# A change to a kernel

A Trainium2 kernel in Tile. Each change is traced through the code before it is run; then its result is given, and at the end why.

## The inputs

The reference program's inputs, by name, type and shape:

~~~text
L0_attn_x: float32 [2, 2048, 256]
L0_attn_qkv_w: float32 [256, 768]
L0_attn_qkv_b: float32 [768]
L0_attn_out_w: float32 [256, 256]
L0_attn_out_b: float32 [256]
L0_ffn_g1: float32 [256]
L0_ffn_be1: float32 [256]
L0_ffn_mix_w: float32 [256, 256]
L0_ffn_mix_b: float32 [256]
L0_ffn_g2: float32 [256]
L0_ffn_be2: float32 [256]
L0_ffn_router_w: float32 [256, 8]
L0_ffn_w1: float32 [8, 256, 1024]
L0_ffn_b1: float32 [8, 1024]
L0_ffn_w2: float32 [8, 1024, 256]
L0_ffn_b2: float32 [8, 256]
~~~

## The kernel

This version passes the check below. Parts that the changes do not touch are left out, as marked.

~~~python
from contextlib import ExitStack
from heapq import heappop, heappush
import concourse.bass as bass
import concourse.tile as tile
from concourse import mybir
from concourse._compat import with_exitstack
from concourse.masks import make_identity
F32 = mybir.dt.float32
F32R = mybir.dt.float32r
I32 = mybir.dt.int32
AF = mybir.ActivationFunctionType
ALU = mybir.AluOpType
AX = mybir.AxisListType
PSUM = bass.MemoryType.PSUM
P = 128
B, S, D = 2, 2048, 256
H, HD = 16, 16
G = 4
F, E = 1024, 8
NTB = B * S // 512
TPB = S // 512
NFC = F // P
# ... lines 23 to 29 stand in the diff
ROW_BV, ROW_OB, ROW_G1, ROW_BE1, ROW_MB = range(5)
COL_BQK, COL_BSW, COL_G2, COL_BE2, COL_B1 = 0, 8, 16, 18, 20
N_COLS = COL_B1 + E * NFC
CST_COS, CST_SIN, CST_ONE, CST_SEL, CST_REV = 0, 8, 16, 24, 28
N_CST = CST_REV + E
@with_exitstack
def seq_postln_kernel(
    ctx: ExitStack,
    tc: tile.TileContext,
    x: bass.AP,
    qkv_w: bass.AP,
# ... lines 41 to 51 left out
):
# ... lines 53 to 55 left out
    rows_col = rows.rearrange("(a c p) -> p a c", c=2, p=P)
    cp = ctx.enter_context(tc.tile_pool(name="cp", bufs=1))
    ident = cp.tile([P, P], F32, name="ident")
    make_identity(nc, ident)
    wide_rows = cp.tile([P, 2, D], F32, name="wide_rows")
    rows_sb = cp.tile([P, 5, 2], F32, name="rows_sb")
    cols_sb = cp.tile([P, N_COLS], F32, name="cols_sb")
    cst_sb = cp.tile([P, N_CST], F32, name="cst_sb")
    tri = cp.tile([P, P], F32, name="tri")
# ... lines 65 to 70 stand in the diff
    x_list = lp.tile([LIST, D + 2], F32, name="x_list")
    acc = lp.tile([B * S + P, D], F32, name="acc")
    accv = acc[0 : B * S].rearrange("(n i p) d -> n p i d", p=P, i=4)
    none = cp.tile([P, D + 2], F32, name="none")
    none_i = cp.tile([P, 1], I32, name="none_i")
    filled: list = []
    placed: list = []
    def wait_for(ins, others):
        for other in others:
            tc.add_manual_dep(
                ins,
                other.name,
# ... lines 83 to 89 stand in the diff
        nc.vector.tensor_scalar(
            r.bitcast(I32), q.bitcast(I32), -1.0, float(0x5F3759DF), ALU.mult, ALU.add
# ... lines 92 to 100 stand in the diff
        ps_sc = actx.enter_context(tc.tile_pool(name="ps_sc", bufs=4, space=PSUM))
        ps_mx = actx.enter_context(tc.tile_pool(name="ps_mx", bufs=3, space=PSUM))
        ps_av = actx.enter_context(tc.tile_pool(name="ps_av", bufs=1, space=PSUM))
        wqk = ap_.tile([P, 2, 2, H, HD], F32, name="wqk")
        wv = ap_.tile([P, 2, H, HD], F32, name="wv")
        ow = ap_.tile([P, 2, D], F32, name="ow")
        mixw = ap_.tile([P, 2, D], F32, name="mixw")
        rw = ap_.tile([P, 2, E], F32, name="rw")
        b2_sb = ap_.tile([E, D], F32, name="b2_sb")
        bqk = ap_.tile([P, 2, 2], F32, name="bqk")
        vt = [ap_.tile([P, 16, 17 * H + 16], F32, name=f"vt{b}", tag=f"vt{b}") for b in range(B)]
        mt = [ap_.tile([P, 4, P], F32, name=f"mt{i}", tag=f"mt{i}") for i in range(2)]
        sel = [ap_.tile([P, P], F32R, name=f"sel{i}", tag=f"sel{i}") for i in range(2)]
        x_in: dict = {}
        def load_x(b, tb):
            n = b * TPB + tb
            x_in[b, tb] = ap_.tile([P, 4, D], F32, name=f"x_in_{n}", tag="x4", bufs=3)
            nc.sync.dma_start(out=x_in[b, tb], in_=xv[n])
        with tc.tile_pool(name="wraw", bufs=1) as wp:
# ... lines 120 to 152 left out
            nc.gpsimd.tensor_copy(none[:, D : D + 1].bitcast(I32), none_i)
            nc.gpsimd.memset(tri, 1.0)
            nc.gpsimd.affine_select(
                out=tri,
                in_=tri,
                pattern=[[1, P]],
                compare_op=ALU.is_gt,
                fill=0.0,
                base=0,
                channel_multiplier=-1,
            )
# ... lines 164 to 169 stand in the diff
            t4 = wp.tile([P, 2, G], F32, name="t4")
            for s in range(2):
                nc.vector.tensor_mul(
# ... lines 173 to 182 left out
            with nc.allow_non_contiguous_dma(reason="the bias, from padded heads to dense ones"):
                for j in range(4):
                    for gl in range(2):
                        at = HD * (4 * gl + j)
# ... lines 187 to 192 left out
            for c in range(2):
                for s in range(2):
# ... lines 195 to 198 left out
                    ):
# ... lines 200 to 203 left out
                        nc.vector.tensor_tensor(dst, t1, t2, op)
                nc.vector.tensor_copy(wv[:, c], wr[:, c, :, 2, :])
            for p in range(2):
# ... lines 207 to 210 left out
                for at in (64 + 2 * p, 65 + 2 * p):
                    nc.vector.tensor_add(t5, t5, ident[:, at : at + 1])
                nc.vector.tensor_copy(sel[p], t5.to_broadcast([P, P]))
# ... lines 214 to 222 stand in the diff
        count = [0]
        def later(steps, fn, cost=0.0, urgent=False):
            count[0] += 1
            heappush(todo[0 if urgent else 1], (now[0] + steps, count[0], cost, fn))
        def work(budget):
            for heap in todo:
                while heap and heap[0][0] <= now[0] and budget > 0:
                    _, _, cost, fn = heappop(heap)
# ... lines 231 to 243 stand in the diff
        parts: dict = {}
        km: dict = {}
        qm: dict = {}
# ... lines 247 to 253 stand in the diff
                    ps[:, i * P : (i + 1) * P], x_in[b, tb][:, i, c * P : (c + 1) * P], ident
                )
            nc.scalar.copy(xT[b, tb][:, c, :], ps)
        def prep_qk(b, tb, s, hh, half):
            key = (b, tb, s, hh)
            if half == 0:
                parts[key] = [
                    ap_.tile([P, 512], F32, name=k, tag=k, bufs=n)
                    for k, n in (("full", 1), ("hi", 2), ("lo", 2))
                ]
            full, hi, lo = parts[key]
            at = slice(256 * half, 256 * half + 256)
            ps = bank("ps_qk", 256)
            for c in range(2):
                nc.tensor.matmul(
                    ps,
                    lhsT=wqk[:, c, s, 8 * hh : 8 * hh + 8, :].rearrange("p h d -> p (h d)"),
                    rhs=xT[b, tb][:, c, at],
                    start=(c == 0),
                    stop=(c == 1),
                )
            nc.scalar.activation(full[:, at], ps, AF.Identity, bias=bqk[:, s, hh : hh + 1])
            if half == 0:
                return
            del parts[key]
            nc.vector.tensor_single_scalar(
                hi.bitcast(I32), full.bitcast(I32), HIGH, ALU.bitwise_and
# ... lines 281 to 289 stand in the diff
            k = kt % 4
            for c in range(2):
                nc.tensor.matmul(
                    ps,
                    lhsT=xT[b, kt // 4][:, c, k * P : (k + 1) * P],
                    rhs=wv[:, c].rearrange("p h d -> p (h d)"),
                    start=(c == 0),
                    stop=(c == 1),
                )
            nc.scalar.copy(
                vt[b][:, kt, 0 : 17 * H].rearrange("p (h c) -> p h c", c=17)[:, :, 0:HD],
# ... lines 301 to 354 stand in the diff
            nc.vector.tensor_single_scalar(
                part(m.bitcast(I32), 0), nmv.bitcast(I32), HIGH, ALU.bitwise_and
            )
            nc.vector.tensor_tensor(part(m, 1), nmv, part(m, 0), ALU.subtract)
            def rows_of():
# ... lines 360 to 384 stand in the diff
                ex = ap_.tile([P, 512], F32, name="ex", tag="ex", bufs=8)
                nc.scalar.activation(ex, sc[j], AF.Exp, scale=0.25)
                out.append(ex)
# ... lines 388 to 398 stand in the diff
                    av[32 * h : 32 * h + 32, :],
                    lhsT=vt[b][:, kt, at : at + 32],
                    rhs=exs[h],
                    start=(kt == 0),
# ... lines 403 to 416 stand in the diff
                    nc.tensor.transpose(ps[:, i, :], avs[:, i * P : (i + 1) * P], ident)
                psv = ps.rearrange("p i (h c) -> p i h c", c=32)
                rd = ap_.tile([P, 4, 4], F32, name="rd", tag="rd", bufs=2)
                nc.vector.reciprocal(rd, psv[:, :, :, HD])
                nc.vector.tensor_tensor(
                    otok[b, qb][:, :, g * 64 : (g + 1) * 64].rearrange(
                        "p i (h d) -> p i h d", d=HD
                    ),
                    psv[:, :, :, 0:HD],
                    rd.unsqueeze(3).to_broadcast([P, 4, 4, HD]),
# ... lines 427 to 433 stand in the diff
            for i in range(4):
                nc.tensor.transpose(ps[:, i * P : (i + 1) * P], src(i, c), ident)
            if scale is None:
                nc.scalar.activation(dst[:, c, :], ps, AF.Identity, bias=bias(c))
            else:
                nc.scalar.activation(dst[:, c, :], ps, AF.Identity, bias=bias(c), scale=scale(c))
        def small(name, *shape):
# ... lines 441 to 451 stand in the diff
                    lambda c=c: turned(
                        lambda i, c: o[:, i, c * P : (c + 1) * P],
                        oT,
# ... lines 455 to 461 left out
            mv = small("mv1", 4, 2)
            def project(i):
                ps = bank("ps_p", D)
                for c in range(2):
                    nc.tensor.matmul(
                        ps,
                        lhsT=oT[:, c, i * P : (i + 1) * P],
                        rhs=ow[:, c, :],
                        start=(c == 0),
                        stop=(c == 1),
                    )
                nc.vector.tensor_add(xr[:, i, :], xr[:, i, :], ps)
                st = ap_.tile([P, 6], F32, name="st", tag="st", bufs=3)
# ... lines 475 to 488 stand in the diff
                nb = small("nb", 4)
                nc.vector.tensor_scalar_add(v[:, 0], mv[:, :, 1], EPS)
# ... lines 491 to 499 stand in the diff
                        xr[:, i, :],
                        AF.Identity,
                        bias=nb[:, i : i + 1],
# ... lines 503 to 509 stand in the diff
                        r1[:, i : i + 1],
# ... lines 511 to 517 stand in the diff
                        2 + c,
                        lambda c=c: turned(
                            lambda i, c: z[:, i, c * P : (c + 1) * P],
                            nT,
                            c,
                            lambda c: rows_sb[:, ROW_G1, c : c + 1],
                            lambda c: rows_sb[:, ROW_BE1, c : c + 1],
                            "ps_nT",
                        ),
# ... lines 527 to 533 stand in the diff
                    nc.tensor.matmul(
                        ps,
                        lhsT=nT[:, c, i * P : (i + 1) * P],
                        rhs=mixw[:, c, :],
                        start=(c == 0),
                        stop=(c == 1),
                    )
                nc.vector.tensor_add(x2[:, i, :], x2[:, i, :], ps)
# ... lines 542 to 561 stand in the diff
                        x2[:, i, :],
                        AF.Identity,
                        bias=nb[:, i : i + 1],
# ... lines 565 to 572 stand in the diff
                    later(
                        2 + c,
                        lambda c=c: turned(
                            lambda i, c: zx[:, 0, i, c * P : (c + 1) * P],
                            n2T,
# ... lines 578 to 584 left out
                later(5, logits, 1.0)
            lg, comb = small("lg", 4, E), small("comb", 4, E)
            def logits():
                ps = bank("ps_l", 4, E)
                for i in range(4):
                    for c in range(2):
                        nc.tensor.matmul(
                            ps[:, i, :],
                            lhsT=n2T[:, c, i * P : (i + 1) * P],
                            rhs=rw[:, c, :],
# ... lines 595 to 610 stand in the diff
                ps = bank("ps_b", 2, D)
                for i in range(2):
                    t = 2 * k + i
                    nc.tensor.matmul(
                        ps[:, i, :],
                        lhsT=cT[:, t * P : (t + 1) * P],
# ... lines 617 to 619 left out
                    )
                nc.vector.tensor_add(
                    xr[:, 2 * k : 2 * k + 2, :], xr[:, 2 * k : 2 * k + 2, :], ps
# ... lines 623 to 630 stand in the diff
                return t.unsqueeze(2).to_broadcast([P, NH, E])
            def first_max(src, one, tag):
                m, k = small(f"m{tag}", NH), small(f"k{tag}", NH)
                nc.vector.tensor_reduce(m, src, AX.X, ALU.max)
                nc.vector.tensor_tensor(one, src, wide(m), ALU.is_equal)
                nc.vector.tensor_mul(one, one, rev)
# ... lines 637 to 650 stand in the diff
                    nc.tensor.matmul(
                        before[:, k].rearrange("p i e -> p (i e)"),
                        lhsT=lhsT,
                        rhs=both.rearrange("p i e -> p (i e)"),
# ... lines 655 to 688 stand in the diff
                            in_=zx[:, k, i, :],
                            in_offset=None,
# ... lines 691 to 723 stand in the diff
            for c in range(2):
# ... lines 725 to 749 stand in the diff
        ET = mybir.EngineType
        with tc.manual_schedule(engines={ET.PE, ET.Activation, ET.DVE, ET.SP}):
            for t in range(AHEAD):
# ... lines 753 to 771 stand in the diff
                work(100.0)
    kp = ctx.enter_context(tc.tile_pool(name="ffn", bufs=1))
# ... lines 774 to 776 left out
    def one_row(name, *shape):
        return kp.tile([1, *shape], F32, name=name)
    cnt, tiles = one_row("cnt", E), one_row("tiles", E)
    nc.vector.tensor_copy(cnt, seen[0:1, :])
    NFULL = 2 * B * S // TILE // 2
    over = one_row("over", E, NFULL)
# ... lines 783 to 791 left out
    run = [one_row(f"run{k}", E) for k in range(2)]
# ... lines 793 to 801 left out
    past, held = one_row("past", NTILE, E), one_row("held", NTILE, E)
# ... lines 803 to 809 left out
    which, start = one_row("which", NTILE), one_row("start", NTILE)
# ... lines 811 to 824 left out
    b1v = cols[:, COL_B1:].rearrange("p (e k) -> e p k", e=E)
    def load_tile(t):
        e = nc.sync.value_load(which_i[0:1, t : t + 1], min_val=0, max_val=E - 1)
        at = nc.sync.value_load(
            start_i[0:1, t : t + 1], min_val=0, max_val=LIST // TILE - 1
        )
        xg = kp.tile([P, 2, D + 2], F32, name=f"xg_{t}", tag="xg", bufs=4)
        ins = nc.sync.dma_start(
# ... lines 833 to 839 stand in the diff
        nc.sync.dma_start(out=w1t, in_=w1v[bass.ds(e, 1)].rearrange("a p c f -> (a p) c f"))
        w2t = kp.tile([P, NFC, D], F32, name=f"w2_{t}", tag="w2", bufs=2)
        nc.sync.dma_start(out=w2t, in_=w2v[bass.ds(e, 1)].rearrange("a p k d -> (a p) k d"))
        return xg, b1, w1t, w2t
    def hidden(t, xg, b1, w1t):
        xT = kp.tile([P, 2, TILE], F32, name=f"xT_{t}", tag="xgT", bufs=2)
        ps = ps_t.tile([P, 2, TILE], F32, name="ps_x", tag="t")
# ... lines 847 to 873 left out
    def add_tile(t, xg, w2t, hT):
        for s in range(2):
# ... lines 876 to 886 left out
            nc.gpsimd.indirect_dma_start(
                out=acc,
                out_offset=bass.IndirectOffsetOnAxis(
# ... lines 890 to 892 left out
                in_offset=None,
                compute_op=ALU.add,
            )
    with tc.manual_schedule(engines={mybir.EngineType.SP}):
        loads = {t: load_tile(t) for t in range(2)}
        before = None
        for t in range(NTILE):
# ... lines 900 to 905 left out
            before = (t, xg, w2t, hT)
        add_tile(*before)
    for n in range(NTB):
        o = kp.tile([P, 4, D], F32, name=f"o_{n}", tag="o", bufs=4)
        nc.sync.dma_start(out=o, in_=accv[n])
        mv = kp.tile([P, 4, 2], F32, name="mv", tag="mvz", bufs=2)
        for i in range(4):
            st = kp.tile([P, 6], F32, name="st", tag="stz", bufs=4)
            nc.vector.bn_stats(st, o[:, i, :])
            nc.vector.bn_aggr(mv[:, i, :], st)
        v, r, q, nb = (
# ... lines 917 to 923 stand in the diff
                o[:, i, :],
                o[:, i, :],
                AF.Identity,
                bias=nb[:, i : i + 1],
# ... lines 928 to 930 left out
def _heads(vec):
    import numpy as np
    t = np.zeros((4, 32, G), vec.dtype)
    t[:, :HD, :] = vec.reshape(G, 4, HD).transpose(1, 2, 0)
    return t.reshape(P, G)
def kernel(**inputs):
# ... lines 937 to 941 left out
    qb = a["L0_attn_qkv_b"].reshape(H, 3, HD)
    rows = np.stack(
# ... lines 944 to 985 left out
    arrays, args = {}, []
    for name, v in given.items():
        v = np.ascontiguousarray(v)
        arrays[f"in_{name}"] = v
        args.append(
            nc.dram_tensor(f"in_{name}", v.shape, mybir.dt.from_np(v.dtype), kind="ExternalInput").ap()
        )
    args.append(nc.dram_tensor("out_0", (B * S, D), F32, kind="ExternalOutput").ap())
# ... lines 994 to 997 left out
~~~

## The check

Each version is built for the chip and then run in the instruction-level simulator with its race detector on. The run must end, and the outputs must be finite and agree with the reference within bounds. A version can fail by a data race, a semaphore race, a deadlock, NaN or inf, wrong values, a read of memory that it has not written, or a refusal by the build. The simulator fills memory that was never written with NaN and refuses most reads of bytes that still belong to an earlier tile. Tile gives a tile its slot at its first write; tiles of one tag take their slots in the order in which the code first writes them, while other ready work may be reordered; a deadlock over slots is found when the kernel is built.

## Change 1, to the kernel above

~~~diff
--- before.py
+++ after.py
@@ -23,7 +23,8 @@
 EPS = 1e-5
 TILE = 256
 NTILE = 2 * B * S // TILE + E - 1
-ROOM = B * S
+NAFTER = (512 + TILE) // P
+ROOM = B * S + TILE
 LIST = E * ROOM + (E - 1) * TILE
 BIG = 3.0e38
 HIGH = -4096
@@ -65,6 +66,8 @@
     ones = cp.tile([P, P], F32, name="ones")
     order_i = cp.tile([P, NTILE], I32, name="order_i")
     order = cp.tile([P, NTILE], F32, name="order")
+    after = cp.tile([P, E, NAFTER], F32, name="after")
+    base = cp.tile([P, E], F32, name="base")
     tok = cp.tile([P, NTB * 4], I32, name="tok")
     seen = cp.tile([P, E], F32, name="seen")
     lp = ctx.enter_context(tc.tile_pool(name="lists", bufs=1, space=bass.MemoryType.DRAM))
@@ -83,7 +86,14 @@
                 mybir.DependencyInfo(mybir.DependencyClass.Sync, mybir.DependencyReason.DATA),
                 reason="rows of the lists",
             )
-    def rsqrt(r, v, q):
+    def op_mul(eng, out, a, k, op, b):
+        if eng is nc.vector:
+            eng.scalar_tensor_tensor(out, a, k, b, op, ALU.mult)
+        else:
+            t = cp.tile(list(a.shape), F32, name="op_mul", tag=f"op_mul{a.shape[1:]}")
+            eng.tensor_single_scalar(t, a, k, op)
+            eng.tensor_mul(out, t, b)
+    def rsqrt(r, v, q, eng):
         nc.vector.tensor_single_scalar(
             q.bitcast(I32), v.bitcast(I32), 1, ALU.logical_shift_right
         )
@@ -92,9 +102,9 @@
         )
         nc.vector.tensor_scalar_mul(v, v, -0.5)
         for _ in range(3):
-            nc.vector.tensor_mul(q, r, r)
-            nc.vector.tensor_mul(q, q, v)
-            nc.vector.scalar_tensor_tensor(r, q, 1.5, r, ALU.add, ALU.mult)
+            eng.tensor_mul(q, r, r)
+            eng.tensor_mul(q, q, v)
+            op_mul(eng, r, q, 1.5, ALU.add, r)
     with ExitStack() as actx:
         ap_ = actx.enter_context(tc.tile_pool(name="attn", bufs=1))
         dp = actx.enter_context(tc.tile_pool(name="stacks", bufs=1, space=bass.MemoryType.DRAM))
@@ -164,6 +174,10 @@
             nc.gpsimd.memset(ones, 1.0)
             nc.gpsimd.iota(order_i, pattern=[[1, NTILE]], base=0, channel_multiplier=0)
             nc.gpsimd.tensor_copy(order, order_i)
+            nc.gpsimd.tensor_scalar_mul(base, order[:, 0:E], float(ROOM))
+            after_i = ap_.tile([P, E, NAFTER], I32, name="after_i", tag="after_i", bufs=1)
+            nc.gpsimd.iota(after_i, pattern=[[ROOM, E], [P, NAFTER]], base=0, channel_multiplier=1)
+            nc.gpsimd.tensor_copy(after, after_i)
             nc.gpsimd.iota(tok, pattern=[[P, NTB * 4]], base=0, channel_multiplier=1)
             nc.gpsimd.memset(seen, 0.0)
             t3 = wp.tile([P, 2, G], F32, name="t3")
@@ -214,9 +228,8 @@
             for c in range(2):
                 at = slice(c * P, (c + 1) * P)
                 nc.vector.tensor_add(mixw[:, c, at], mixw[:, c, at], ident)
-        units = [(b, g) for b in range(B) for g in range(G)]
-        NU = len(units)
-        NSTEP = NU * TPB * 16
+        visits = [(b, qb, g) for b in range(B) for qb in range(TPB) for g in range(G)]
+        NSTEP = len(visits) * 16
         AHEAD = 20
         now = [0]
         todo: list = [[], []]
@@ -231,13 +244,16 @@
                     fn()
                     budget -= cost
         held: set = set()
-        def holding(names, fn, *args):
-            if held & set(names):
-                later(1, lambda: holding(names, fn, *args))
+        def holding(name, fn, *args):
+            if name in held:
+                later(1, lambda: holding(name, fn, *args))
             else:
-                held.update(names)
+                held.add(name)
                 fn(*args)
+        leading = [True]
         def bank(name, *shape):
+            if leading[0]:
+                return ps_sc.tile([P, *shape], F32, name=name, tag="sc")
             return ps_mx.tile([P, *shape], F32, name=name, tag="mx")
         xT: dict = {}
         stack: dict = {}
@@ -247,7 +263,7 @@
         mrow: dict = {}
         def prep_x(b, tb, c):
             if c == 0:
-                xT[b, tb] = ap_.tile([P, 2, 512], F32, name=f"xT_{b}_{tb}", tag="xo", bufs=6)
+                xT[b, tb] = ap_.tile([P, 2, 512], F32, name=f"xT_{b}_{tb}", tag="xo", bufs=5)
             ps = bank("ps_x", 512)
             for i in range(4):
                 nc.tensor.transpose(
@@ -281,9 +297,10 @@
             )
             nc.gpsimd.tensor_sub(lo, full, hi)
             name = f"st_{b}_{tb}_{s}_{hh}"
-            t = dp.tile([4, P, 512], F32, name=name, tag=name)
-            for r, part in enumerate((hi, lo, hi, lo) if s == 0 else (hi, hi, lo, lo)):
-                nc.gpsimd.dma_start(out=t[r], in_=part)
+            stored = (hi, lo, hi) if s == 0 else (hi, lo)
+            t = dp.tile([8, len(stored), HD, 512], F32, name=name, tag=name)
+            for r, part in enumerate(stored):
+                nc.gpsimd.dma_start(out=t[:, r], in_=part)
             stack[key] = t
         def prep_v(b, kt):
             ps = bank("ps_v", D)
@@ -301,54 +318,60 @@
                 ps.rearrange("p (h d) -> p h d", d=HD),
             )
         def load_stack(dst, b, tb, s, g, pair):
-            t = stack[b, tb, s, g // 2].rearrange("r (h d) s -> h r d s", d=HD)
             for j in range(2):
-                nc.sync.dma_start(
-                    out=dst[64 * j : 64 * j + 64].bitcast(F32), in_=t[4 * (g % 2) + 2 * pair + j]
-                )
-        def load_k(u):
-            b, g = units[u]
-            km[u] = []
+                t = stack[b, tb, s, g // 2][4 * (g % 2) + 2 * pair + j]
+                rows_ = dst[64 * j : 64 * j + 64].bitcast(F32)
+                if s == 1:
+                    two = t.rearrange("r d s -> (r d) s").unsqueeze(0).to_broadcast([2, 32, 512])
+                    nc.sync.dma_start(out=rows_, in_=two)
+                    continue
+                for k in range(2):
+                    nc.sync.dma_start(out=rows_[32 * k : 32 * k + 32], in_=t[k : k + 2])
+        def load_k(w):
+            b, _, g = visits[w]
+            km[w] = [
+                ap_.tile([P, S], F32R, name=f"km_{w}_{pair}", tag=f"km{pair}", bufs=3)
+                for pair in range(2)
+            ]
+            for tb in range(TPB):
+                for pair in range(2):
+                    load_stack(km[w][pair][:, tb * 512 : (tb + 1) * 512], b, tb, 1, g, pair)
+        def load_q(w):
+            b, qb, g = visits[w]
+            qm[w] = []
             for pair in range(2):
-                t = ap_.tile([P, S], F32R, name=f"km_{u}_{pair}", tag=f"km{pair}", bufs=2)
-                for tb in range(TPB):
-                    load_stack(t[:, tb * 512 : (tb + 1) * 512], b, tb, 1, g, pair)
-                km[u].append(t)
-        def load_q(u, qb):
-            b, g = units[u]
-            qm[u, qb] = []
-            for pair in range(2):
-                t = ap_.tile([P, 512], F32R, name=f"qm_{u}_{qb}_{pair}", tag=f"qm{pair}", bufs=3)
+                t = ap_.tile([P, 512], F32R, name=f"qm_{w}_{pair}", tag=f"qm{pair}", bufs=3)
                 load_stack(t, b, qb, 0, g, pair)
-                qm[u, qb].append(t)
+                qm[w].append(t)
         pm: dict = {}
         def maxima(t, half):
             w, kt = divmod(t, 16)
-            u, qb = divmod(w, TPB)
             i = 2 * kt + half
             qt, kb, pair = i // 8, (i // 2) % 4, i % 2
+            if w == 0:
+                qt, kb = kb, qt
             if i == 0:
-                pm[u, qb] = ap_.tile([P, 4, 4, 4], F32, name=f"pm_{u}_{qb}", tag="pm", bufs=2)
+                pm[w] = ap_.tile([P, 4, 4, 4], F32, name=f"pm_{w}", tag="pm", bufs=2)
             ps = [bank("ps_mx", 512) for _ in range(2)]
             for j in range(2):
                 r = slice(64 * j, 64 * j + 64)
                 nc.tensor.matmul(
                     ps[j],
-                    lhsT=qm[u, qb][pair][r, qt * P : (qt + 1) * P],
-                    rhs=km[u][pair][r, kb * 512 : (kb + 1) * 512],
+                    lhsT=qm[w][pair][r, qt * P : (qt + 1) * P],
+                    rhs=km[w][pair][r, kb * 512 : (kb + 1) * 512],
                     start=True,
                     stop=True,
                 )
             for j in range(2):
                 nc.vector.tensor_reduce(
-                    pm[u, qb][:, qt, 2 * pair + j, kb : kb + 1], ps[j], AX.X, ALU.max
+                    pm[w][:, qt, 2 * pair + j, kb : kb + 1], ps[j], AX.X, ALU.max
                 )
             if i == 31:
-                maxima_done(u, qb)
-        def maxima_done(u, qb):
-            m = mt[qb % 2]
+                maxima_done(w)
+        def maxima_done(w):
+            m = mt[w % 2]
             nm = ap_.tile([P, 4, 4], F32, name="nm", tag="nm", bufs=2)
-            nc.vector.tensor_reduce(nm, pm.pop((u, qb)), AX.X, ALU.max, negate=True)
+            nc.vector.tensor_reduce(nm, pm.pop(w), AX.X, ALU.max, negate=True)
             def part(t, low):
                 return t.rearrange("p i (j k l) -> p i k j l", j=2, l=2)[:, :, 0:2, :, low]
             nmv = nm.rearrange("p i (k j) -> p i k j", j=2)
@@ -360,25 +383,25 @@
                 ps = bank("ps_m", 512)
                 for i in range(4):
                     nc.tensor.transpose(ps[:, i * P : (i + 1) * P], m[:, i, :], ident)
-                t = ap_.tile([P, 512], F32R, name=f"mrow_{u}_{qb}", tag="mrow", bufs=2)
+                t = ap_.tile([P, 512], F32R, name=f"mrow_{w}", tag="mrow", bufs=2)
                 nc.scalar.copy(t, ps)
-                mrow[u, qb] = t
-            later(1, rows_of, 0.5, urgent=True)
-        def scores(u, qb, kt, pair):
+                mrow[w] = t
+            later(2, rows_of, 0.5, urgent=True)
+        def scores(w, kt, pair):
             sc = [ps_sc.tile([P, 512], F32, name="ps_sc", tag="sc") for _ in range(2)]
             for j in range(2):
                 r = slice(64 * j, 64 * j + 64)
                 nc.tensor.matmul(
                     sc[j],
-                    lhsT=km[u][pair][r, kt * P : (kt + 1) * P],
-                    rhs=qm[u, qb][pair][r, :],
+                    lhsT=km[w][pair][r, kt * P : (kt + 1) * P],
+                    rhs=qm[w][pair][r, :],
                     start=True,
                     stop=False,
                 )
             for j in range(2):
                 r = slice(64 * j, 64 * j + 64)
                 nc.tensor.matmul(
-                    sc[j], lhsT=sel[pair][r, :], rhs=mrow[u, qb][r, :], start=False, stop=True
+                    sc[j], lhsT=sel[pair][r, :], rhs=mrow[w][r, :], start=False, stop=True
                 )
             out = []
             for j in range(2):
@@ -388,11 +411,11 @@
             return out
         av_of: dict = {}
         otok: dict = {}
-        def values(u, qb, kt, exs):
-            b, g = units[u]
+        def values(w, kt, exs):
+            b, _, g = visits[w]
             if kt == 0:
-                av_of[u, qb] = ps_av.tile([P, 512], F32, name=f"av_{u}_{qb}", tag="av")
-            av = av_of[u, qb]
+                av_of[w] = ps_av.tile([P, 512], F32, name=f"av_{w}", tag="av")
+            av = av_of[w]
             for h in range(4):
                 at = 17 * (4 * g + h)
                 nc.tensor.matmul(
@@ -403,14 +426,14 @@
                     stop=(kt == 15),
                 )
             if kt == 15:
-                attn_out(u, qb)
-        def attn_out(u, qb):
-            b, g = units[u]
-            av = av_of.pop((u, qb))
+                attn_out(w)
+        def attn_out(w):
+            b, qb, g = visits[w]
+            av = av_of.pop(w)
             avs = ap_.tile([P, 512], F32, name="avs", tag="avs", bufs=2)
             nc.scalar.copy(avs, av)
             if g == 0:
-                otok[b, qb] = ap_.tile([P, 4, D], F32, name=f"otok_{b}_{qb}", tag="xo", bufs=6)
+                otok[b, qb] = ap_.tile([P, 4, D], F32, name=f"otok_{b}_{qb}", tag="xo", bufs=5)
             def divide():
                 ps = bank("ps_o", 4, P)
                 for i in range(4):
@@ -427,7 +450,7 @@
                     ALU.mult,
                 )
                 if g == G - 1:
-                    later(1, lambda: holding(("oT", "mv1"), block, b, qb))
+                    later(1, lambda: holding("chain", block, b, qb))
             later(1, divide, 0.5, urgent=True)
         def turned(src, dst, c, scale, bias, name):
             ps = bank(name, 512)
@@ -441,11 +464,13 @@
             return ap_.tile([P, *shape], F32, name=name, tag=name, bufs=1)
         def block(b, qb):
             n = b * TPB + qb
+            eng = nc.gpsimd if n < NTB - 1 else nc.vector
+            pitch = 3 if n < NTB - 1 else 1
             o = otok.pop((b, qb))
             xr = ap_.tile([P, 4, D], F32, name=f"xr_{n}", tag="x4", bufs=3)
             nc.sync.dma_start(out=xr, in_=xv[n])
             nc.gpsimd.tensor_add(xr, xr, wide_rows[:, 0:1, :].to_broadcast([P, 4, D]))
-            oT = ap_.tile([P, 2, 512], F32, name=f"oT_{n}", tag="oT", bufs=1)
+            oT = ap_.tile([P, 2, 512], F32, name=f"oT_{n}", tag="fT", bufs=1)
             for c in range(2):
                 later(
                     c,
@@ -475,14 +500,13 @@
                 nc.vector.bn_stats(st, xr[:, i, :])
                 nc.vector.bn_aggr(mv[:, i, :], st)
                 if i == 3:
-                    held.discard("oT")
-                    later(1, lambda: holding(("z", "x2", "nT", "mv2"), norms, n, xr, mv))
+                    later(1, lambda: norms(n, xr, mv, eng, pitch))
             for i in range(4):
-                later(3 + i, lambda i=i: project(i), 1.0)
-        def norms(n, xr, mv):
-            z = ap_.tile([P, 4, D], F32, name=f"z_{n}", tag="z", bufs=1)
+                later(3 + pitch * i, lambda i=i: project(i), 1.0)
+        def norms(n, xr, mv, eng, pitch):
+            z = ap_.tile([P, 4, D], F32, name=f"z_{n}", tag="zx", bufs=1)
             x2 = ap_.tile([P, 4, D], F32, name=f"x2_{n}", tag="x2", bufs=1)
-            nT = ap_.tile([P, 2, 512], F32, name=f"nT_{n}", tag="nT", bufs=1)
+            nT = ap_.tile([P, 2, 512], F32, name=f"nT_{n}", tag="fT", bufs=1)
             mv2 = small("mv2", 4, 2)
             def normalize():
                 v, r, q = (small(k, 2, 4) for k in ("v12", "r12", "q12"))
@@ -491,9 +515,9 @@
                 nc.vector.tensor_scalar(
                     v[:, 1], mv[:, :, 1], 1.0 + EPS, EPS * EPS, ALU.mult, ALU.add
                 )
-                rsqrt(r, v, q)
+                rsqrt(r, v, q, eng)
                 r1, r2 = r[:, 0], r[:, 1]
-                nc.vector.scalar_tensor_tensor(nb, mv[:, :, 0], -1.0, r2, ALU.mult, ALU.mult)
+                op_mul(eng, nb, mv[:, :, 0], -1.0, ALU.mult, r2)
                 for i in range(4):
                     nc.scalar.activation(
                         z[:, i, :],
@@ -503,7 +527,7 @@
                         scale=r2[:, i : i + 1],
                     )
                 for i in range(4):
-                    nc.vector.tensor_scalar(
+                    eng.tensor_scalar(
                         xr[:, i, :],
                         xr[:, i, :],
                         mv[:, i, 0:1],
@@ -511,7 +535,6 @@
                         ALU.subtract,
                         ALU.mult,
                     )
-                held.discard("mv1")
                 nc.gpsimd.tensor_add(x2, xr, wide_rows[:, 1:2, :].to_broadcast([P, 4, D]))
                 for c in range(2):
                     later(
@@ -527,7 +550,7 @@
                         0.5,
                     )
                 for i in range(4):
-                    later(5 + i, lambda i=i: mix(i), 1.0)
+                    later(5 + pitch * i, lambda i=i: mix(i), 1.0)
             def mix(i):
                 ps = bank("ps_mix", D)
                 for c in range(2):
@@ -542,20 +565,17 @@
                 st = ap_.tile([P, 6], F32, name="st", tag="st", bufs=3)
                 nc.vector.bn_stats(st, x2[:, i, :])
                 nc.vector.bn_aggr(mv2[:, i, :], st)
-                if i == 0:
-                    held.discard("z")
                 if i == 3:
-                    held.discard("nT")
-                    later(1, lambda: holding(("zx", "n2T", "lg"), lists, n, xr, x2, mv2))
+                    later(1, lambda: lists(n, xr, x2, mv2, eng))
             normalize()
-        def lists(n, xr, x2, mv):
+        def lists(n, xr, x2, mv, eng):
             zx = ap_.tile([P, 2, 4, D + 2], F32, name=f"zx_{n}", tag="zx", bufs=1)
-            n2T = ap_.tile([P, 2, 512], F32, name=f"n2T_{n}", tag="n2T", bufs=1)
+            n2T = ap_.tile([P, 2, 512], F32, name=f"n2T_{n}", tag="fT", bufs=1)
             def make_rows():
                 v, r, q, nb = (small(k, 4) for k in ("v3", "r3", "q3", "nb3"))
                 nc.vector.tensor_scalar_add(v, mv[:, :, 1], EPS)
-                rsqrt(r, v, q)
-                nc.vector.scalar_tensor_tensor(nb, mv[:, :, 0], -1.0, r, ALU.mult, ALU.mult)
+                rsqrt(r, v, q, eng)
+                op_mul(eng, nb, mv[:, :, 0], -1.0, ALU.mult, r)
                 for i in range(4):
                     nc.scalar.activation(
                         zx[:, 0, i, 0:D],
@@ -565,8 +585,6 @@
                         scale=r[:, i : i + 1],
                     )
                 nc.gpsimd.tensor_add(xr, xr, x2)
-                held.discard("x2")
-                held.discard("mv2")
                 nc.gpsimd.tensor_copy(zx[:, 0, :, D].bitcast(I32), tok[:, 4 * n : 4 * n + 4])
                 nc.gpsimd.tensor_copy(zx[:, 1, :, 0 : D + 1], zx[:, 0, :, 0 : D + 1])
                 for c in range(2):
@@ -595,16 +613,17 @@
                             start=(c == 0),
                             stop=(c == 1),
                         )
-                nc.vector.tensor_copy(lg, ps)
-                held.discard("n2T")
-                later(1, lambda: choose(lg, comb, n, zx, lambda: later(1, bias, 1.0)))
+                if eng is nc.gpsimd:
+                    nc.scalar.copy(lg, ps)
+                else:
+                    eng.tensor_copy(lg, ps)
+                later(1, lambda: choose(lg, comb, n, zx, eng, lambda: later(1, bias, 1.0)))
             def bias():
-                cT = ap_.tile([E, 512], F32, name=f"cT_{n}", tag="cT", bufs=1)
+                cT = ap_.tile([E, 512], F32, name=f"cT_{n}", tag="x2", bufs=1)
                 ps = ps_mx.tile([E, 512], F32, name="ps_c", tag="mx")
                 for i in range(4):
                     nc.tensor.transpose(ps[:, i * P : (i + 1) * P], comb[:, i, :], ident)
                 nc.scalar.copy(cT, ps)
-                held.discard("lg")
                 for k in range(2):
                     later(2 + k, lambda k=k: add_bias(cT, k), 1.0)
             def add_bias(cT, k):
@@ -623,8 +642,9 @@
                 )
                 if k == 1:
                     nc.sync.dma_start(out=accv[n], in_=xr)
+                    held.discard("chain")
             make_rows()
-        def choose(lg, comb, n, zx, then):
+        def choose(lg, comb, n, zx, eng, then):
             NH = 4
             rev = cst_sb[:, CST_REV : CST_REV + E].unsqueeze(1).to_broadcast([P, NH, E])
             def wide(t):
@@ -637,14 +657,24 @@
                 nc.vector.tensor_reduce(k, one, AX.X, ALU.max)
                 nc.vector.tensor_tensor(one, one, wide(k), ALU.is_equal)
                 return m
+            def over_experts(dst, src):
+                if eng is nc.vector:
+                    nc.vector.tensor_reduce(dst, src, AX.X, ALU.add)
+                    return
+                half = small("half", NH, E // 2)
+                eng.tensor_add(half, src[:, :, 0:4], src[:, :, 4:8])
+                eng.tensor_add(half[:, :, 0:2], half[:, :, 0:2], half[:, :, 2:4])
+                eng.tensor_add(dst, half[:, :, 0], half[:, :, 1])
             one = [small(f"one{k}", NH, E) for k in range(2)]
             rest, both = small("rest", NH, E), small("both", NH, E)
             top = first_max(lg, one[0], "1")
-            nc.vector.scalar_tensor_tensor(rest, one[0], -BIG, lg, ALU.mult, ALU.add)
-            first_max(rest, one[1], "2")
-            nc.vector.tensor_add(both, one[0], one[1])
-            nc.vector.tensor_sub(rest, lg, wide(top))
-            nc.scalar.activation(rest, rest, AF.Exp)
+            def second():
+                nc.vector.scalar_tensor_tensor(rest, one[0], -BIG, lg, ALU.mult, ALU.add)
+                first_max(rest, one[1], "2")
+                eng.tensor_add(both, one[0], one[1])
+                nc.vector.tensor_sub(rest, lg, wide(top))
+                nc.scalar.activation(rest, rest, AF.Exp)
+                later(1, places, 0.3)
             def places():
                 before = bank("ps_before", 2, NH, E)
                 for k, lhsT in enumerate((tri, ones)):
@@ -655,34 +685,29 @@
                         start=True,
                         stop=True,
                     )
+                if eng is nc.gpsimd:
+                    in_psum, before = before, small("before", 2, NH, E)
+                    nc.scalar.copy(before, in_psum)
                 tot = small("tot", NH)
                 nc.vector.tensor_reduce(tot, rest, AX.X, ALU.add)
                 nc.vector.reciprocal(tot, tot)
-                nc.vector.tensor_mul(rest, rest, both)
-                nc.vector.tensor_mul(comb, rest, wide(tot))
+                eng.tensor_mul(rest, rest, both)
+                eng.tensor_mul(comb, rest, wide(tot))
                 place = small("place", NH, E)
                 for i in range(NH):
-                    nc.vector.tensor_add(place[:, i, :], before[:, 0, i, :], seen)
-                    nc.vector.tensor_add(seen, seen, before[:, 1, i, :])
-                nc.vector.scalar_tensor_tensor(
-                    place,
-                    order[:, 0:E].unsqueeze(1).to_broadcast([P, NH, E]),
-                    float(ROOM),
-                    place,
-                    ALU.mult,
-                    ALU.add,
-                )
+                    eng.tensor_add(place[:, i, :], before[:, 0, i, :], seen)
+                    eng.tensor_add(seen, seen, before[:, 1, i, :])
+                eng.tensor_add(place, place, base.unsqueeze(1).to_broadcast([P, NH, E]))
                 at_i = ap_.tile([P, 2, NH], I32, name="at_i", tag="at_i", bufs=2)
                 for k in range(2):
                     w, s = small("w", NH, E), small("s", NH)
-                    nc.vector.tensor_mul(w, place, one[k])
-                    nc.vector.tensor_reduce(s, w, AX.X, ALU.add)
-                    nc.vector.tensor_copy(at_i[:, k, :], s)
-                    nc.vector.tensor_mul(w, comb, one[k])
-                    nc.vector.tensor_reduce(zx[:, k, :, D + 1], w, AX.X, ALU.add)
+                    eng.tensor_mul(w, place, one[k])
+                    over_experts(s, w)
+                    eng.tensor_copy(at_i[:, k, :], s)
+                    eng.tensor_mul(w, comb, one[k])
+                    over_experts(zx[:, k, :, D + 1], w)
                 for i in range(NH):
                     for k in range(2):
-                        held.discard("zx")
                         ins = nc.gpsimd.indirect_dma_start(
                             out=x_list,
                             out_offset=bass.IndirectOffsetOnAxis(ap=at_i[:, k, i : i + 1], axis=0),
@@ -691,33 +716,48 @@
                         ).ins
                         tc.declare_no_dep(ins, group="lists", reason="no two tokens share a place")
                         tc.add_to_no_dep_group("lists", ins)
-                        wait_for(ins, filled)
+                        if n == NTB - 1:
+                            wait_for(ins, filled)
                         placed.append(ins)
+                if n == NTB - 2:
+                    fill_after()
                 then()
-            later(1, places, 0.3)
-        def fill(k):
+            later(1, second, 0.1)
+        def fill_after():
+            at = ap_.tile([P, E, NAFTER], F32, name="after", tag="after", bufs=1)
+            at_i = ap_.tile([P, E, NAFTER], I32, name="after_i", tag="after_i", bufs=1)
+            nc.gpsimd.tensor_add(at, after, seen.unsqueeze(2).to_broadcast([P, E, NAFTER]))
+            nc.gpsimd.tensor_copy(at_i, at)
+            for e in range(E):
+                for k in range(NAFTER):
+                    ins = nc.gpsimd.indirect_dma_start(
+                        out=x_list,
+                        out_offset=bass.IndirectOffsetOnAxis(ap=at_i[:, e, k : k + 1], axis=0),
+                        in_=none,
+                        in_offset=None,
+                    ).ins
+                    tc.declare_no_dep(ins, group="lists", reason="after all rows so far")
+                    tc.add_to_no_dep_group("lists", ins)
+                    filled.append(ins)
+        def no_tokens():
             ins = nc.sync.dma_start(
-                out=x_list[k * NFILL * P : (k + 1) * NFILL * P].rearrange("(a p) w -> p a w", p=P),
-                in_=none.unsqueeze(1).to_broadcast([P, NFILL, D + 2]),
+                out=x_list[E * ROOM :].rearrange("(a p) w -> p a w", p=P),
+                in_=none.unsqueeze(1).to_broadcast([P, (LIST - E * ROOM) // P, D + 2]),
             )
             filled.append(ins.ins)
-        def prep_block(at, b, tb, qk, v, turn=True):
-            if turn:
-                later(at - 6, lambda: load_x(b, tb))
-                for c in range(2):
-                    later(at + c, lambda c=c: prep_x(b, tb, c), 0.5)
-                at += 3
-            for s, hh in qk:
-                for half in range(2):
-                    later(at, lambda a=(b, tb, s, hh, half): prep_qk(*a), 1.0)
-                    at += 1
-            if v:
-                for kt in range(4 * tb, 4 * tb + 4):
-                    later(at, lambda kt=kt: prep_v(b, kt), 1.0)
-                    at += 1
         def all_qk(b, tb, s, hh):
             for half in range(2):
                 prep_qk(b, tb, s, hh, half)
+        def small_steps(at, items):
+            for fn, cost, *args in items:
+                later(at, lambda fn=fn, args=args: fn(*args), cost)
+                at += 1
+        def qk_items(b, tb, which):
+            return [
+                (prep_qk, 1.0, b, tb, s, hh, half) for s, hh in which for half in range(2)
+            ]
+        def v_items(b, tb):
+            return [(prep_v, 1.0, b, kt) for kt in range(4 * tb, 4 * tb + 4)]
         for tb in range(TPB):
             if tb >= 2:
                 load_x(0, tb)
@@ -725,25 +765,35 @@
                 prep_x(0, tb, c)
             if tb == 0:
                 all_qk(0, 0, 0, 0)
-                load_q(0, 0)
+                load_q(0)
             all_qk(0, tb, 1, 0)
         load_k(0)
+        load_q(1)
+        load_k(1)
+        now[0] = -AHEAD
+        for tb in range(TPB):
+            later(0, lambda tb=tb: all_qk(0, tb, 1, 1), 1.0)
+        later(0, lambda: all_qk(0, 0, 0, 1), 1.0)
+        for tb in range(TPB):
+            for fn, cost, *args in v_items(0, tb):
+                later(4, lambda fn=fn, args=args: fn(*args), 0.5)
+        now[0] = 0
+        at = 12
         for tb in range(1, TPB):
-            all_qk(0, tb, 0, 0)
-        for kt in range(16):
-            prep_v(0, kt)
-        load_q(0, 1)
-        for tb in range(TPB):
-            prep_block(2 + 4 * tb, 0, tb, ((1, 1), (0, 1)), False, turn=False)
-            prep_block(100 + 25 * tb, 1, tb, ((1, 0), (0, 0), (1, 1), (0, 1)), True)
-        for u in range(1, NU):
-            later(64 * u - 58, lambda u=u: load_k(u))
-        for w in range(2, NU * TPB):
-            later(16 * w - AHEAD - 6, lambda w=w: load_q(w // TPB, w % TPB))
-        NFILL = 10
-        for k in range(LIST // P // NFILL):
-            later(40 + 5 * k, lambda k=k: fill(k))
+            small_steps(at, qk_items(0, tb, ((0, 0), (0, 1))))
+            at += 4
+        for tb, at in enumerate((38, 52, 104, 168)):
+            later(at - 6, lambda tb=tb: load_x(1, tb))
+            small_steps(at, [(prep_x, 0.5, 1, tb, c) for c in range(2)])
+            small_steps(
+                at + 3,
+                qk_items(1, tb, ((1, 0), (1, 1), (0, 0), (0, 1))) + v_items(1, tb),
+            )
+        for w in range(2, len(visits)):
+            later(16 * w - AHEAD - 10, lambda w=w: load_k(w))
+            later(16 * w - AHEAD - 6, lambda w=w: load_q(w))
         later(36, lambda: nc.sync.dma_start(out=acc[B * S :], in_=none[:, 0:D]))
+        later(37, no_tokens)
         def max_step(t, half):
             if t < NSTEP:
                 maxima(t, half)
@@ -753,19 +803,19 @@
                 now[0] = t - AHEAD
                 for half in range(2):
                     max_step(t, half)
-                work(0.1)
+                work(1.0)
+            leading[0] = False
             before = None
             for t in range(NSTEP):
                 now[0] = t
                 w, kt = divmod(t, 16)
-                u, qb = divmod(w, TPB)
-                exs = scores(u, qb, kt, 0) + scores(u, qb, kt, 1)
+                exs = scores(w, kt, 0) + scores(w, kt, 1)
                 max_step(t + AHEAD, 0)
                 work(1.0)
                 if before is not None:
                     values(*before)
                 max_step(t + AHEAD, 1)
-                before = (u, qb, kt, exs)
+                before = (w, kt, exs)
             values(*before)
             while todo[0] or todo[1]:
                 now[0] += 1
@@ -833,7 +883,7 @@
             out=xg, in_=x_tiles[bass.ds(at, 1)].rearrange("a p s w -> (a p) s w")
         ).ins
         if t == 0:
-            wait_for(ins, placed)
+            wait_for(ins, filled + placed)
         b1 = kp.tile([P, NFC], F32, name=f"b1_{t}", tag="b1", bufs=3)
         nc.sync.dma_start(out=b1, in_=b1v[bass.ds(e, 1)].rearrange("a p k -> (a p) k"))
         w1t = kp.tile([P, 2, F], F32, name=f"w1_{t}", tag="w1", bufs=2)
@@ -917,7 +967,7 @@
             kp.tile([P, 4], F32, name=k, tag=k, bufs=2) for k in ("vz", "rz", "qz", "nbz")
         )
         nc.vector.tensor_scalar_add(v, mv[:, :, 1], EPS)
-        rsqrt(r, v, q)
+        rsqrt(r, v, q, nc.vector)
         nc.vector.scalar_tensor_tensor(nb, mv[:, :, 0], -1.0, r, ALU.mult, ALU.mult)
         for i in range(4):
             nc.scalar.activation(
~~~

### Trace

1. The hunks, in order.
- Constants: `NAFTER` = 768/128 = 6, `ROOM` = 4352, `LIST` = 34816 + 1792 = 36608 rows, 143 tiles.
- `cp` gains `after` [P,8,6] and `base` [P,8].
- `op_mul` is new, with a scratch tile in `cp`; `rsqrt` takes `eng`.
- Setup writes `base`, `after_i`, `after`.
- `visits` (b, qb, g), 32 entries; `NSTEP` = 512.
- `holding` takes one name; `bank` uses tag `sc` while `leading`.
- `xo` bufs go from 6 to 5.
- Stacks become [8, 3 or 2, 16, 512].
- `load_stack` is rewritten, `load_k`, `load_q` are keyed by w; `km` bufs go from 2 to 3.
- `maxima` swaps qt and kb at w = 0; `rows_of` is 2 steps later.
- `scores`, `values`, `attn_out` are keyed by w.
- The block chain runs under `"chain"`; `oT`, `nT`, `n2T` share `fT`, `z` shares `zx`, `cT` shares `x2`; arithmetic moves to GpSimd for n < 7.
- `choose` gains `second`, `over_experts` and an SBUF `before`.
- `fill` becomes `fill_after` and `no_tokens`; only n = 7 waits on `filled`.
- New step schedule; the first gather waits on `filled + placed`.

2. Stack layout. `t[:, r]` takes head, d, token, the order of the 128 partitions of `part`. For Q, `t[0:2]` puts hi, lo in rows 0 to 31 and `t[1:3]` puts lo, hi in rows 32 to 63. For K the broadcast gives hi, lo, hi, lo. The contraction holds hi·hi, lo·lo, lo·hi, hi·lo: all four products. Element counts agree: 64×512 against 2×32×512, and 32×512 against 2×16×512. The Trainium skill, "DMA: Bandwidth & Descriptors", allows a source to repeat; each destination element is named once. The head index `4 * (g % 2) + 2 * pair + j` peaks at 7.

3. Is each stack written before its load? `load_q(1)` and `load_k(1)` have g = 1, so hh = 0, prepared in the opening loop. The five `all_qk` items run at steps −20 to −16, the sixteen V items two per step at −15 to −8. `load_k(2)` at step 2 and `load_q(2)` at 6 find hh = 1 present. `load_q(4)` at 38 needs the items of steps 12 to 15. `load_k(16)` at 226 needs batch 1, finished near 182. The heap pops by time, so producers precede these loads in the code.

4. Could a late load leave `km[w]` or `qm[w]` missing? `maxima` first touches w at step 16w − 20, before `work`. `load_q(3)` is due at 22, sits behind the cost 1.0 item of step 22, and runs at 23; the need is at 28. An urgent 0.5 item leaves budget for one more pop. At 52 and 53 the two `prep_x` items fit in one step. Chain 0 runs from about 67 to 107, and its `project` and `mix` items are 3 steps apart, so `load_q(8)` at 102 precedes 108. `rows_of` runs at 16w − 3, ahead of `scores` at 16w. The swap at w = 0 still visits all 16 (qt, kb) pairs of `pm`.

5. Slots. `load_k(w)` at 16w − 30 needs the slot of w − 3, last read at 16w − 33: w = 3 gives 18 against 15, w = 31 gives 466 against 463. `load_q` has four steps more. For `xo`: four `xT` tiles, then `otok_0_0` at 17 as the fifth, with `xT_0_0` done at −8. At 52 the live ones are `otok_0_0`, `xT_1_0`, `xT_1_1`. For `x4` at 98: `xr_0` and `x_in_6`, two of three. A chain lasts about 40 steps and starts every 64, so `otok` tiles do not pile up.

6. The removed holds protected bufs=1 tags; does `"chain"` cover them? `nT` is written after `project(3)`, the last reader of `oT`. `n2T` follows `mix(3)`. `zx` is written in `make_rows`, after the `turned` reads of `z`. `cT` follows `nc.gpsimd.tensor_add(xr, xr, x2)`. `held.discard("chain")` comes after `add_bias(cT, 1)`, so the next `oT`, `z` and `x2` wait only on readers earlier in the code. No cycle forms.

7. GpSimd and PSUM. The Trainium skill, "PSUM — Partial Sum Buffer", bars GpSimd from PSUM. `lg` is copied by `nc.scalar.copy(lg, ps)`, and `before` is rebound to SBUF by `nc.scalar.copy(before, in_psum)` ahead of both `eng.tensor_add` lines. `q`, `r`, `mv`, `xr`, `rest`, `w`, `half` are SBUF tiles. For n = 7 VectorE takes one PSUM input per add. The same page warns about row tiles sharing a bank; `maxima` takes two live tiles, also from `sc` with its 4 banks.

8. Values. `op_mul` yields (q + 1.5)·r and (−mv)·r as before. `over_experts` folds 8 to 4 to 2 to 1. `base` = e·4352, and places stay below 34816, exact in fp32. Each GpSimd result feeds the next instruction on the same partitions, through tiles that Tile tracks.

9. Are list rows read unwritten? `after` = p + 4352e + 128k, so `fill_after` writes rows seen to seen + 767 of each expert, with `seen` read after the adds of block 6. Block 7 adds at most 512 rows per expert and rounding adds at most 255: 767, covered. The largest row is 3584 + 767 = 4351, inside `ROOM`. Rows below `seen` come from scatters 0 to 6. `no_tokens` writes the 14×128 tail rows. The lines that compute `start` for idle tiles (803 to 824) are left out.

10. Races on `x_list`. Scatters 0 to 6 write rows below `seen`; fills write at or above it; `no_tokens` writes from 34816 up. These sets are disjoint, and the 48 fills have distinct indices. Block 7 overwrites filled rows. The DMA page of step 2 says one queue does not order two DMAs, and `if n == NTB - 1: wait_for(ins, filled)` supplies the completion wait; `filled` is complete since `places` of block 6 ran a chain earlier. The first gather waits on all writers, and later gathers are issued by SP behind that wait.

11. Space per partition: `km` adds 16 KiB; `xo` frees 4, `fT` 8, `z` 4, `cT` 2. The new small tiles add about 1 KiB, so the total shrinks. PSUM stays at 4 + 3 + 1 banks.

12. No printed line gives a fault. The riskiest new access is the scatter of block 7 over rows just filled, closed by `wait_for(ins, filled)`, with the gather closed by `wait_for(ins, filled + placed)`. What remains open lies in the unprinted `start` lines and in the builder's handling of the reshaped DMAs and the late `cp` tile. The version is expected to pass.

Verdict before the run: it passes the check (chance of passing: 70 in 100).

### Result

The version failed with a data race.

~~~text
RaceCondition: Single-core race (core 0)
WRITE(x_list_77) without proper synchronization with prior op WRITE(x_list_77) that updates DMASW2_49 to 368, but this WRITE only waited on DMASW2_49 >= 352. Both are SDMA packets (numbered per (queue, engine) ring, over the whole run, in the order their producers registered them): prior is packet #178 on SWDGE queue 0 (qPoolDynamic) engine 3; current is packet #184 on SWDGE queue 0 (qPoolDynamic) engine 0: different SDMA engines of one queue, and nothing but a waited semaphore orders packets across engines. Remedy: wait the earlier DMA's semaphore before issuing the later one, or keep every p [cut]
Prior Instruction I-22527 :  PL DMACopy wait:S[DMASW2_49]>=352 out=[dt.float32@x_list_77_set:[[258, 36608], [1, 258]]] in=[dt.float32@none_79_set:[[258, 128], [1, 258]], dt.int32@after_i_22396_set+42:[[48, 128], [1, 1]], R[Pool_last_index_22525]] queue=qPoolDynamic mode=Copy oob_is_err=True cce_op=AluOpType.bypass single_packet=False ant_dge_precooked=False  update:S[DMASW2_49]+=16
Current Instruction I-23490 :  PL DMACopy wait:S[DVE_49]>=2713 out=[dt.float32@x_list_77_set:[[258, 36608], [1, 258]]] in=[dt.float32@zx_7_23382_set:[[2064, 128], [1, 258]], dt.int32@at_i_23473_set:[[8, 128], [1, 1]], R[Pool_last_index_23488]] queue=qPoolDynamic mode=Copy oob_is_err=True cce_op=AluOpType.bypass single_packet=False ant_dge_precooked=False  update:S[DMASW0_49]+=16
~~~

## Trying a fix

The message pairs two Pool scatters. `after_i` offset 42 is 6·7 + 0, so the prior one is `fill_after` for e = 7, k = 0, raising DMASW2_49 to 368. The current one reads `zx_7` and the first column of `at_i`: block 7's first scatter. It meets just-filled rows on another engine, with only 352 waited, the wait that the prior fill carries itself. `filled` is complete by then, so `wait_for(ins, filled)` was asked for but gave no wait on this fill. The change put the fills into `"lists"` by `tc.add_to_no_dep_group("lists", ins)`, the group against which block 7 declares no dependency; likely that drops the requested edge too. A repair must keep block 7 and the fills in different groups. Regrouping block 7 leaves fills unordered against earlier, disjoint scatters. The message is cut in its remedy.

~~~diff
--- before.py
+++ after.py
@@ -715,6 +715,7 @@
                             in_offset=None,
                         ).ins
-                        tc.declare_no_dep(ins, group="lists", reason="no two tokens share a place")
-                        tc.add_to_no_dep_group("lists", ins)
+                        group = "last_lists" if n == NTB - 1 else "lists"
+                        tc.declare_no_dep(ins, group=group, reason="no two tokens share a place")
+                        tc.add_to_no_dep_group(group, ins)
                         if n == NTB - 1:
                             wait_for(ins, filled)
~~~

Block 7's eight scatters then share a group only with each other, where their rows are distinct. Their overlap with fills is open to Tile's tracking and to the edges of `wait_for`, so 368 should be waited. Blocks 0 to 6 and the 48 fills keep their group. No tile or slot is added, and the new edges all point backwards. The remaining risk is that the edges were lost for another reason, or a fault in the unprinted `start` lines. Chance of passing: 80 in 100.

The patched version passed the check.

The pass shows that moving block 7 out of `"lists"` closes the race; how the edge was lost stays inferred. The patch cures it and keeps every change. It may also order block 7 after scatters 0 to 6, whose rows are disjoint: more than needed. "A repair must keep block 7 and the fills in different groups" is too strong: fills in no group, like the old `fill`, fit too (untested). The patched version was not run on a chip.

## Why change 1 failed

The deciding rule comes from the Trainium skill, "DMA: Bandwidth & Descriptors": a shared queue does not order one DMA's write after the write of an earlier DMA; a wait on the earlier DMA's completion semaphore does. Before the change the scatters already declared independence within `"lists"`, but `fill` had never joined that group, so their order after the fills stood.

On a chip the failing version is exposed (not run): a late fill would replace a token's row with `none`.

The trace in hindsight. Step 10 found the right overlap ("Block 7 overwrites filled rows") and closed it wrongly: "`if n == NTB - 1: wait_for(ins, filled)` supplies the completion wait". It assumed that the manual edge takes effect. Two lines above that `if` stands `tc.declare_no_dep(ins, group="lists", reason="no two tokens share a place")`. That reason is true among scatters and false against fills, which share rows with block 7. Step 1 never listed the fills' membership, and step 12 repeated the false closure.

The row counts of steps 1 and 9 hold on recount (36608 rows; 767; 4351). Three slips change no conclusion. In step 3 `load_q(4)`, with g = 0, needs only the items of steps 12 and 13. In step 5 `load_k(3)` runs at 19, not 18, behind the cost 1.0 item of step 18, and `xT_0_0` is last read at −14, not −8, since the V items of its block are the first four.

To carry over. When a change adds DMAs to a no-dependency group, list every instruction that declares no dependency on that group and check that none reads or writes the rows that the added DMAs write, unless a wait that does not depend on the group orders the two. A manual wait between two such instructions cannot be counted on to close the race.
